# A change to a kernel

A Trainium2 kernel in raw Bass. Each change is traced through the code before it is run; then its result is given, and at the end why.

## The inputs

From the reference program:

~~~python
kernel_name = 'mk_xattn_seq_d2_seqx_r8_c1c2a3'
~~~

The reference program's inputs, by name, type and shape:

~~~text
x: float32 [128, 64, 160]
ctx_2048: float32 [128, 64, 256]
L0_xattn_Wq: float32 [160, 160]
L0_xattn_Wk: float32 [160, 256]
L0_xattn_Wv: float32 [160, 256]
L0_xattn_Wk_ip: float32 [160, 256]
L0_xattn_Wv_ip: float32 [160, 256]
L0_xattn_Wo: float32 [160, 160]
L0_xattn_bo: float32 [160]
L1_xattn_a1_wq: float32 [160, 1280]
L1_xattn_a1_wk: float32 [160, 1280]
L1_xattn_a1_wv: float32 [160, 1280]
L1_xattn_a1_wo: float32 [1280, 160]
L1_xattn_a1_bo: float32 [160]
L1_xattn_a2_wq: float32 [160, 1280]
L1_xattn_a2_wk: float32 [256, 1280]
L1_xattn_a2_wv: float32 [256, 1280]
L1_xattn_a2_wo: float32 [1280, 160]
L1_xattn_a2_bo: float32 [160]
L1_xattn_ff_w1: float32 [160, 1280]
L1_xattn_ff_b1: float32 [1280]
L1_xattn_ff_w2: float32 [640, 160]
L1_xattn_ff_b2: float32 [160]
L1_xattn_ln1_g: float32 [160]
L1_xattn_ln1_b: float32 [160]
L1_xattn_ln2_g: float32 [160]
L1_xattn_ln2_b: float32 [160]
L1_xattn_ln3_g: float32 [160]
L1_xattn_ln3_b: float32 [160]
~~~

## The kernel

This version passes the check below. Parts that the changes do not touch are left out, as marked.

~~~python
from contextlib import ExitStack
import numpy as np
from concourse import mybir
import concourse.bass as bass
F32 = mybir.dt.float32
F32R = mybir.dt.float32r
ALU = mybir.AluOpType
ACT = mybir.ActivationFunctionType
AX = mybir.AxisListType
P = 128
SEQS, SEQ, DIM, CTX = 128, 64, 160, 256
TOKENS = SEQS * SEQ
TILES = 4
GROUP = TILES * P
GROUPS = TOKENS // GROUP
REM = DIM - P
COPIES = P // REM
# ... lines 18 to 23 left out
FF_CHUNKS = FF // P
# ... lines 25 to 27 left out
def real(g):
    return not (isinstance(g, int) and g < 0)
# ... lines 30 to 36 left out
class Loads:
    def __init__(self, nc):
        self.staged = [nc.alloc_semaphore(f"w_staged{i}") for i in range(2)]
        self.rounded = nc.alloc_semaphore("w_rounded")
        self.split = nc.alloc_semaphore("w_split")
        self.loaded = nc.alloc_semaphore("w_loaded")
        self.arrivals, self.jobs, self.plain = [0, 0], 0, 0
    def plain_loads(self, sp, tiles):
        for tile, source in tiles:
            sp.dma_start(tile, source).then_inc(self.loaded, 16)
# ... lines 47 to 61 left out
class Splitter:
    TIMES = [(0, s) for s in range(4, UNITS)] + [(g, s) for g in (1, GROUPS - 1) for s in range(UNITS)]
    def __init__(self, nc, ctx, tag, loads, jobs):
        self.loads, self.jobs, self.first = loads, jobs, loads.jobs
        self.stage = [ctx.enter_context(nc.sbuf_tensor(f"{tag}_stage{i}", [P, PIECE], F32)) for i in range(2)]
        self.arrived = []
# ... lines 68 to 72 left out
    def load(self, act, n):
        if n < len(self.jobs):
            source, hi, lo = self.jobs[n]
            if n >= 2:
                act.wait_ge(self.loads.split, self.first + n - 1)
            act.dma_start(self.stage[n % 2][:, 0:source.shape[1]], source).then_inc(self.loads.staged[n % 2], 16)
    def round_hi(self, act, n):
# ... lines 80 to 83 left out
        act.wait_ge(self.loads.staged[n % 2], self.arrived[n])
        act.activation(hi, self.stage[n % 2][:, 0:source.shape[1]], ACT.Copy).then_inc(self.loads.rounded, 1)
    def rest_lo(self, dve, n):
# ... lines 87 to 95 left out
        part.then_inc(self.loads.split, 1)
    def at(self, body, step, split):
        if isinstance(body, int) and (body, step) in self.TIMES:
# ... lines 99 to 101 left out
def row(v):
    return v.rearrange("(a n) -> a n", a=1).broadcast_to([P, v.shape[0]])
class Softmax:
    def __init__(self, nc, ctx, tag):
        def sem(name):
            return nc.alloc_semaphore(f"{tag}_{name}")
        def sb(name, shape):
            return ctx.enter_context(nc.sbuf_tensor(f"{tag}_{name}", shape, F32))
        def pb(name):
            return ctx.enter_context(nc.psum_tensor(f"{tag}_{name}", [P, 512], F32))
# ... lines 112 to 131 left out
        self.normed = sem("normed")
# ... lines 133 to 137 left out
    def constants(self, dve):
        for b in range(2):
            for c in range(2):
                dve.memset(self.own[b * 64:(b + 1) * 64, c:c + 1], float(b == c)).then_inc(self.set, 1)
        dve.wait_ge(self.set, 4)
# ... lines 143 to 149 left out
    def shift(self, dve, g, u):
# ... lines 151 to 153 left out
        if real(g2):
            dve.wait_ge(self.normed, g2 * UNITS + u2 + 1)
        dve.tensor_tensor(self.e[r][:], s, self.top[:, r, :].unsqueeze(2).broadcast_to([P, BLOCKS, 64]),
                          ALU.subtract).then_inc(self.shifted, 1)
    def add_up(self, dve, g, u):
        dve.wait_ge(self.exped, g * UNITS + u + 1)
        dve.tensor_reduce(self.total[:, u % 2, :], self.e[u % 2][:], axis=AX.X, op=ALU.add).then_inc(self.summed, 1)
# ... lines 161 to 163 left out
    def make_factor(self, dve, g, u):
# ... lines 165 to 167 left out
        if real(g2):
            dve.wait_ge(self.normed, g2 * UNITS + u2 + 1)
        dve.tensor_tensor(self.factor[:, r, :, :], self.inverse[:, r, :].unsqueeze(2).broadcast_to([P, BLOCKS, 2]),
                          self.own[:].unsqueeze(1).broadcast_to([P, BLOCKS, 2]), ALU.mult).then_inc(self.factored, 1)
# ... lines 172 to 193 left out
    def normalise(self, pool, g, u):
        r = u % 2
        g2, u2 = back(g, u, 2)
        pool.wait_ge(self.factored, g * UNITS + u + 1)
        if real(g2):
            pool.wait_ge(self.transposed, 2 * (g2 * UNITS + u2 + 1))
        pool.tensor_tensor(self.prob[r][:].rearrange("p k (b j) -> p k b j", b=2),
                           self.e[r][:].unsqueeze(2).broadcast_to([P, BLOCKS, 2, 64]),
                           self.factor[:, r, :, :].unsqueeze(3).broadcast_to([P, BLOCKS, 2, 64]),
                           ALU.mult).then_inc(self.normed, 1)
    def transpose(self, pe, identity, g, u):
        pe.wait_ge(self.normed, g * UNITS + u + 1)
        g1, u1 = back(g, u, 1)
        for half, copied in enumerate((self.copied_a, self.copied_b)):
            if real(g1):
                pe.wait_ge(copied, g1 * UNITS + u1 + 1)
            for k in range(4):
                last = pe.transpose(self.turned[half][:, k * P:(k + 1) * P],
                                    self.prob[u % 2][:, 4 * half + k, :], identity[:])
            last.then_inc(self.transposed, 1)
class Norm:
    def __init__(self, nc, ctx, tag):
        def sem(name):
            return nc.alloc_semaphore(f"{tag}_{name}")
        def sb(name, shape, dt=F32):
            return ctx.enter_context(nc.sbuf_tensor(f"{tag}_{name}", shape, dt))
        self.x = sb("x", [P, TILES, DIM])
        self.xr = sb("xr", [P, TILES, DIM])
        self.xo = sb("xo", [P, TILES, DIM])
        self.hat = sb("hat", [P, TILES, DIM])
        self.n = sb("n", [P, TILES, 2 * P])
        self.stats = sb("stats", [P, TILES, 6])
        self.mv = sb("mv", [P, TILES, 2])
        self.rstd = sb("rstd", [P, TILES])
# ... lines 228 to 234 stand in the diff
        self.again = sem("again")
        self.stored = sem("stored")
# ... lines 237 to 246 left out
        self.split = sem("split")
        self.resid = sem("resid")
        self.multiplied = sem("multiplied")
        self.added = sem("added")
    def constants(self, pool):
# ... lines 252 to 269 stand in the diff
                dve.wait_ge(self.hatted, TILES * g)
                dve.wait_ge(self.veps, g)
        dve.bn_stats(self.stats[:, t, :], self.x[:, t, :]).then_inc(self.stat, 1)
        dve.wait_ge(self.stat, TILES * g + t + 1)
# ... lines 274 to 279 stand in the diff
        pool.tensor_tensor(self.rstd[:], self.mv[:, :, 1], self.eps[:], ALU.add).then_inc(self.veps, 1)
# ... lines 281 to 286 stand in the diff
            if real(g - 1):
                dve.wait_ge(self.ready, 2 * g)
# ... lines 289 to 316 stand in the diff
               .then_inc(self.split, 1)
        else:
# ... lines 319 to 338 stand in the diff
        def sb(name, shape, dt=F32):
# ... lines 340 to 348 stand in the diff
        sm = Softmax(nc, ctx, tag + "_sm")
        queries = [sb(f"queries{i}", [P, GROUP]) for i in range(2)]
# ... lines 351 to 362 left out
        if cross:
# ... lines 364 to 366 left out
            c_arrived = sem("c_arrived")
# ... lines 368 to 374 left out
        block = ctx.enter_context(nc.Block())
        @block.sync
        def _(sp):
            def load_ctx(g):
                if real(g - 1):
                    sp.wait_ge(c_turned, 2 * g)
# ... lines 381 to 410 stand in the diff
                        sm.normalise(pool, g - 1, UNITS - 1)
                    elif u1 >= 0 and front:
# ... lines 413 to 421 stand in the diff
        def _(act):
            def queries_in(g, s):
                g2, u2 = back(g, s, 2)
                act.wait_ge(q_out, g * UNITS + s + 1)
                if real(g2):
# ... lines 427 to 474 left out
            over_groups(act, body)
        @block.vector
# ... lines 477 to 487 stand in the diff
                        sm.shift(dve, *back(g, s, 1))
# ... lines 489 to 493 left out
                    if s == 0 and front and cross:
# ... lines 495 to 510 left out
                    if s == 4 and tail:
                        ln.add(dve, sm.y, g - 1, 1)
                        ln.add(dve, sm.y, g - 1, 2)
# ... lines 514 to 517 left out
                    if s > 0 and (front if s >= 3 else tail):
# ... lines 519 to 528 stand in the diff
            over_groups(dve, body)
        @block.tensor
        def _(pe):
# ... lines 532 to 538 stand in the diff
                parts = [(q_hi[:, 0, cols], ln.hi[:, 0, :]), (q_lo[:, 0, cols], ln.hi[:, 0, :]),
                         (q_hi[:, 0, cols], ln.lo[:]), (q_rem[:, cols], ln.hi[:, 1, :])]
                for n, (w, moving) in enumerate(parts):
                    last = pe.matmul(bank[:], w, moving, start=n == 0, stop=n == len(parts) - 1)
                last.then_inc(q_out, 1)
            def project_keys(g, u):
# ... lines 545 to 557 left out
                for n, (w, moving) in enumerate(parts):
                    last = pe.matmul(bank[:], w, moving, start=n == 0, stop=n == len(parts) - 1)
                last.then_inc(k_out, 1)
            def project_values(g, s):
                pe.wait_ge(q_in, g * UNITS + s + 1)
                for i, (t, c0, n) in enumerate(v_slots[s]):
# ... lines 564 to 571 left out
                    for k, (w, moving) in enumerate(parts):
                        last = pe.matmul(sm.proj[s % 2][:, i * n:(i + 1) * n], w, moving,
                                         start=k == 0, stop=k == len(parts) - 1)
                last.then_inc(v_out, 1)
            def score(g, u):
# ... lines 577 to 582 left out
                for t in range(TILES):
                    for b in range(2):
                        seq = 2 * t + b
                        last = pe.matmul(sm.scores[u % 2][b * 64:(b + 1) * 64, t * P:(t + 1) * P],
                                         queries[u % 2][:, seq * 64:(seq + 1) * 64], keys[u % 2][:, seq, :],
                                         start=True, stop=True)
                last.then_inc(sm.scored, 1)
            def times_values(g, u):
# ... lines 591 to 596 left out
                for t in range(TILES):
                    for h in range(2):
                        head = 2 * u + h
                        last = pe.matmul(sm.out[h * 64:(h + 1) * 64, t * P:(t + 1) * P],
                                         values[:, t, head * 64:(head + 1) * 64], sm.probT[u % 2][:, 2 * t + h, :],
                                         start=True, stop=True)
# ... lines 603 to 612 stand in the diff
                last.then_inc(ln.multiplied, 1)
            def turn(g, part):
                if real(g - 1):
# ... lines 616 to 620 left out
                ln.transpose(pe, identity, sm.proj, g, part)
# ... lines 622 to 630 stand in the diff
            def body(g, front, tail, ahead):
# ... lines 632 to 637 stand in the diff
                        score(*back(g, s, 1))
                    if s == 0 and front:
                        for part in range(2):
                            turn(g, part)
                        if cross:
# ... lines 643 to 658 left out
                    if s > 0 and (front if s >= 3 else tail):
                        sm.transpose(pe, identity, *back(g, s, 3))
# ... lines 661 to 664 left out
                    if s == 4 and tail:
# ... lines 666 to 676 stand in the diff
        def sb(name, shape, dt=F32):
            return ctx.enter_context(nc.sbuf_tensor(f"{tag}_{name}", shape, dt))
        def pb(name):
            return ctx.enter_context(nc.psum_tensor(f"{tag}_{name}", [P, 512], F32))
# ... lines 681 to 689 stand in the diff
        hidden = sb("hidden", [P, FF_CHUNKS, GROUP])
# ... lines 691 to 697 left out
        block = ctx.enter_context(nc.Block())
        @block.sync
# ... lines 700 to 723 stand in the diff
                    ln.affine(pool, g + 1)
                if front:
                    ln.residual(pool, g)
# ... lines 727 to 730 left out
        def _(act):
            def body(g, front, tail, ahead):
                if front:
                    for part in range(2):
                        ln.round_hi(act, banks, g, part)
                    for j in range(FF_CHUNKS):
                        g2, j2 = chunk_back(g, j, 2) if j >= 2 else (g - 1, FF_CHUNKS - 1)
                        act.wait_ge(g_out, g * FF_CHUNKS + j + 1)
                        if real(g2):
                            act.wait_ge(gated, g2 * FF_CHUNKS + j2 + 1)
                        act.activation(gate[j % 2][:], psg[j % 2][:], ACT.Gelu,
                                       bias=b1_sb[:, FF_CHUNKS + j:FF_CHUNKS + j + 1]).then_inc(gelued, 1)
            act.wait_ge(loads.loaded, loaded)
            over_groups(act, body)
# ... lines 745 to 755 stand in the diff
                if ahead:
                    for t in range(TILES):
                        ln.statistics(dve, g + 1, t)
                if tail:
                    for t in range(TILES):
                        ln.add(dve, psy[t % 2], g - 1, t)
                for j in range(FF_CHUNKS):
                    if front:
                        dve.wait_ge(gelued, g * FF_CHUNKS + j + 1)
                        dve.wait_ge(a_out, g * FF_CHUNKS + j + 1)
                        dve.scalar_tensor_tensor(hidden[:, j, :], psa[j % 2][:], b1_sb[:, j:j + 1], gate[j % 2][:],
                                                 ALU.add, ALU.mult).then_inc(gated, 1)
                    if ahead and j == 0:
                        for t in range(TILES):
                            ln.normalise(dve, g + 1, t)
            dve.wait_ge(loads.loaded, loaded)
            over_groups(dve, body)
        @block.tensor
        def _(pe):
# ... lines 775 to 796 stand in the diff
                            if real(g2):
# ... lines 798 to 801 left out
                            for n, (w, moving) in enumerate(parts):
                                last = pe.matmul(bank[:], w, moving, start=n == 0, stop=n == len(parts) - 1)
# ... lines 804 to 810 stand in the diff
    def pair_and_quad(u):
# ... lines 812 to 815 left out
    x_in = x_dram.rearrange("(g t p) c -> g p t c", t=TILES, p=P)
    ctx_in = ctx_dram.rearrange("(g t p) c -> g p t c", t=TILES, p=P)
    x_out = out_dram.rearrange("(g t p) c -> g p t c", t=TILES, p=P)
    with ExitStack() as ctx:
        def sem(name):
            return nc.alloc_semaphore(f"{tag}_{name}")
        def sb(name, shape, dt=F32):
            return ctx.enter_context(nc.sbuf_tensor(f"{tag}_{name}", shape, dt))
        (q_hi, q_lo, q_rem), (k_hi, k_lo, _) = weights.parts
# ... lines 825 to 833 stand in the diff
        splitter = Splitter(nc, ctx, tag, loads, following.jobs)
# ... lines 835 to 842 stand in the diff
        c_hi, c_lo = sb("c_hi", [P, 2, GROUP], F32R), sb("c_lo", [P, 2, GROUP], F32R)
        queries = sb("queries", [P, 2, GROUP])
        keys = sb("keys", [P, 2, GROUP])
# ... lines 846 to 852 stand in the diff
        split = sem("split")
# ... lines 854 to 857 left out
        v_out, v_in = sem("v_out"), sem("v_in")
# ... lines 859 to 866 stand in the diff
            engine.wait_ge(k_in, 2 * g + (1 if u < 8 else 2))
            if real(g2):
                engine.wait_ge(sm.scored, g2 * UNITS + u2 + 1)
            seqs = keys[:, q // 4, tp * pair:(tp + 1) * pair].rearrange("p (b j) -> p b j", j=64)
            engine.tensor_tensor(diagonal[u % 2][:], seqs.unsqueeze(2).broadcast_to([P, 4, 4, 64]),
                                 mask_sb[:, q, :].unsqueeze(1).unsqueeze(3).broadcast_to([P, 4, 4, 64]),
# ... lines 873 to 875 left out
        def _(sp):
            def load(g):
                if real(g - 1):
                    sp.wait_ge(spread, 2 * g)
                sp.dma_start(x[:], x_in[g]).then_inc(arrived, 16)
                if real(g - 1):
                    sp.wait_ge(turned, 4 * g)
                sp.dma_start(c_x[:], ctx_in[g]).then_inc(c_arrived, 16)
            def body(g, front, tail, ahead):
                if isinstance(g, int) and g == 0:
                    load(0)
                    loads.plain_loads(sp, plain)
# ... lines 888 to 903 stand in the diff
                pool.wait_ge(rounded, 4 * g + 3 + c)
# ... lines 905 to 907 left out
            def body(g, front, tail, ahead):
                if isinstance(g, int) and g == 0:
                    context_lo(0, 0)
                    context_lo(0, 1)
                for s in range(UNITS):
                    if s in (7, 8) and ahead:
                        context_lo(g + 1, s - 7)
                    if front and s + 1 in pools:
                        diagonal_keys(pool, g, s + 1)
# ... lines 917 to 925 stand in the diff
            def spread_x(g):
                act.wait_ge(arrived, 16 * (g + 1))
                if real(g - 1):
                    act.wait_ge(turned, 4 * (g - 1) + 2)
                act.activation(xn[:, :, 0:P], x[:, :, 0:P], ACT.Copy).then_inc(spread, 1)
                act.activation(xn[:, :, P:2 * P].rearrange("p t (c r) -> p t c r", c=COPIES),
                                 x[:, :, P:DIM].unsqueeze(2).broadcast_to([P, TILES, COPIES, REM]), ACT.Copy).then_inc(spread, 1)
# ... lines 933 to 939 left out
            def values_in(g, tp):
# ... lines 941 to 945 left out
                for h in range(4):
                    last = act.activation(
# ... lines 948 to 950 left out
                    last.then_inc(v_in, 1)
# ... lines 952 to 962 left out
            def body(g, front, tail, ahead):
# ... lines 964 to 971 left out
                for s in range(UNITS):
# ... lines 973 to 987 left out
                    if s == 8 and ahead:
# ... lines 989 to 992 left out
                    for at, c in ((2, 0), (4, 1)):
# ... lines 994 to 1000 stand in the diff
        @block.vector
        def _(dve):
            sm.constants(dve)
            dve.wait_ge(loads.loaded, loaded)
            def rest_lo(g, part):
                dve.wait_ge(rounded, 4 * g + part + 1)
                if part == 0:
                    dve.tensor_tensor(lo[:], sm.proj[0][:], hi[:, 0, :].bitcast(F32), ALU.subtract).then_inc(split, 1)
# ... lines 1009 to 1021 stand in the diff
                        own.rest_lo(dve, n)
# ... lines 1023 to 1025 left out
                for s in range(UNITS):
                    if s == 6 and ahead:
# ... lines 1028 to 1035 left out
                    if front if s >= 1 else tail:
                        sm.shift(dve, *back(g, s, 1))
# ... lines 1038 to 1044 stand in the diff
                        rest_lo(g + 1, 0)
                    if s == 9 and ahead:
# ... lines 1047 to 1050 left out
        def _(pe):
            def turn(g, part):
# ... lines 1053 to 1057 left out
                else:
                    pe.wait_ge(c_arrived, 16 * (g + 1))
                    pe.wait_ge(split, 2 * g + part - 1)
                for t in range(TILES):
                    cols = slice((part % 2) * P, (part % 2 + 1) * P)
                    source = xn[:, t, cols] if part < 2 else c_x[:, t, cols]
                    last = pe.transpose(bank[:, t * P:(t + 1) * P], source, identity[:])
                last.then_inc(turned, 1)
            def project_queries(g, c):
                cols = slice(c * P, (c + 1) * P)
                if c == 0:
                    pe.wait_ge(split, 2 * g + 2)
# ... lines 1070 to 1074 left out
                for n, (w, moving) in enumerate(parts):
                    last = pe.matmul(sm.proj[0][:], w, moving, start=n == 0, stop=n == len(parts) - 1)
                last.then_inc(q_out, 1)
            def project_keys(g, c):
# ... lines 1079 to 1086 left out
                for n, (w, moving) in enumerate(parts):
                    last = pe.matmul(sm.proj[1][:], w, moving, start=n == 0, stop=n == len(parts) - 1)
                last.then_inc(k_out, 1)
            def project_values(g, tp):
                pe.wait_ge(k_in if tp else q_in, 2 * g + 2)
                for i in range(2):
                    t = 2 * tp + i
                    for c in range(2):
                        last = pe.matmul(sm.proj[tp][:, i * DIM:(i + 1) * DIM], c_t[:, c, t * P:(t + 1) * P],
                                         wv_sb[:, c, :], start=c == 0, stop=c == 1)
                last.then_inc(v_out, 1)
            def score(g, u):
# ... lines 1099 to 1105 left out
                for i in range(2):
                    for b in range(2):
                        first = (2 * tp + i) * P + b * 64
                        last = pe.matmul(sm.scores[u % 2][b * 64:(b + 1) * 64, i * 256:(i + 1) * 256],
                                         queries[:, q // 4, first:first + 64],
                                         diagonal[u % 2][:, 2 * i + b, :, :], start=True, stop=True)
                last.then_inc(sm.scored, 1)
            def times_values(g, u):
# ... lines 1114 to 1121 left out
                for i in range(2):
                    for h in range(4):
                        head = 4 * h + q if q < 4 else 16 + h
                        last = pe.matmul(sm.out[32 * h:32 * h + 32, col + i * P:col + (i + 1) * P],
                                         values[:, 2 * tp + i, head, :], sm.probT[u % 2][:, 4 * i + h, :],
                                         start=u in (0, 8) and i == 0, stop=q >= 3, skip_group_check=True)
                last.then_inc(sm.valued, 1)
# ... lines 1129 to 1139 stand in the diff
                    for part in range(4):
                        turn(0, part)
                    pe.wait_ge(loads.split, own.first + len(own.jobs))
                    project_queries(0, 0)
                    project_keys(0, 0)
                for s in range(UNITS):
# ... lines 1146 to 1162 left out
                    if s == 7 and ahead:
                        project_queries(g + 1, 0)
                    if s == 8 and ahead:
                        project_keys(g + 1, 0)
            over_groups(pe, body)
def build(nc, a, out):
    with ExitStack() as ctx, ExitStack() as self_ctx, ExitStack() as ff_ctx, ExitStack() as cross_ctx:
# ... lines 1170 to 1190 stand in the diff
        out[:w.shape[0], :w.shape[1]] = w
        return out
    def stacked(w):
        return np.concatenate([w[:P]] + [w[P:]] * COPIES)
    get = {k: np.asarray(v) for k, v in inputs.items()}
    a = {"x": get["x"].reshape(TOKENS, DIM), "ctx": get["ctx_2048"].reshape(TOKENS, CTX)}
    a["ip_wq"] = stacked(padded(get["L0_xattn_Wq"].T, DIM, 2 * P))
    a["ip_wk"] = padded(get["L0_xattn_Wk"].T, CTX, 2 * P)
    a["ip_wv"] = get["L0_xattn_Wv"].T
    wo = get["L0_xattn_Wo"].T
# ... lines 1201 to 1224 left out
~~~

## The check

Each version is built for the chip and then run in the instruction-level simulator with its race detector on. The run must end, and the outputs must be finite and agree with the reference within bounds. A version can fail by a data race, a semaphore race, a deadlock, NaN or inf, wrong values, a read of memory that it has not written, or a refusal by the build. The simulator fills memory that was never written with NaN and refuses most reads of bytes that still belong to an earlier tile. The race detector takes semaphore waits and drains, with what follows from them, as order. Queue order serves between TensorE's matmuls and transposes, except in the row-tile case below; on another engine it does not order a compute instruction's write after an earlier compute instruction's read, whatever the distance. It also counts as data races, when nothing orders them, two engines on one PSUM bank and 32-partition quadrant, reads included; two matmuls from different row tiles of one tiling mode into one bank and quadrant; and two Pool instructions in which different Q7 cores both read or both write the same 16 partitions, the cores being counted from each operand's start partition. A wait on an engine's compute instruction covers its earlier compute instructions. Most reads of SBUF or PSUM bytes last written under another tensor's name are refused, padding included.

## Change 1, to the kernel above

~~~diff
--- before.py
+++ after.py
@@ -228,7 +228,10 @@
         self.power = sb("power", [P, TILES])
         self.eps = sb("eps", [P, TILES])
         self.ahead = sb("ahead", [P, 1])
-        self.gain, self.shift, self.bias = sb("gain", [P, DIM]), sb("shift", [P, DIM]), sb("bias", [P, DIM])
+        self.gains = [sb(f"gain{i}", [P, DIM]) for i in range(2)]
+        self.shifts = [sb(f"shift{i}", [P, DIM]) for i in range(2)]
+        self.bias = sb("bias", [P, DIM])
+        self.phase, self.normed, self.done = 0, -GROUPS, 0
         self.hi = sb("hi", [P, 2, GROUP], F32R)
         self.lo = sb("lo", [P, GROUP], F32R)
         self.arrived = sem("arrived")
@@ -252,18 +255,27 @@
         pool.memset(self.power[:], -0.5).then_inc(self.set, 1)
         pool.memset(self.eps[:], EPS).then_inc(self.set, 1)
         pool.wait_ge(self.set, 2)
-    def load(self, sp, x_in, g):
+    def next_phase(self):
+        self.phase, self.normed, self.done = self.phase + 1, self.normed + GROUPS, self.done + GROUPS
+    def vectors(self, phase, gain, shift):
+        return [(self.gains[phase % 2][:], row(gain)), (self.shifts[phase % 2][:], row(shift))]
+    def load(self, sp, x_in, g, n):
+        g = g + self.normed
+        sp.wait_ge(self.stored, 16 * (g + 1))
         if real(g - 1):
             sp.wait_ge(self.hatted, TILES * g)
-        sp.dma_start(self.x[:], x_in[g]).then_inc(self.arrived, 16)
+        sp.dma_start(self.x[:], x_in[n]).then_inc(self.arrived, 16)
     def load_again(self, sp, x_in, g):
-        if real(g - 1):
-            sp.wait_ge(self.added, TILES * g)
+        if self.normed >= 0:
+            sp.wait_ge(self.stored, 16 * (g + self.normed + 1))
+        if real(g + self.done - 1):
+            sp.wait_ge(self.added, TILES * (g + self.done))
         sp.dma_start(self.xr[:], x_in[g]).then_inc(self.again, 16)
     def store(self, sp, x_out, g):
-        sp.wait_ge(self.added, TILES * (g + 1))
+        sp.wait_ge(self.added, TILES * (g + self.done + 1))
         sp.dma_start(x_out[g], self.xo[:]).then_inc(self.stored, 16)
     def statistics(self, dve, g, t):
+        g = g + self.normed
         if t == 0:
             dve.wait_ge(self.arrived, 16 * (g + 1))
             if real(g - 1):
@@ -274,6 +286,7 @@
         dve.memset(self.ahead[:], 0.0)
         dve.bn_aggr(self.mv[:, t, :], self.stats[:, t, :]).then_inc(self.var, 1)
     def inverse_root(self, pool, g):
+        g = g + self.normed
         pool.wait_ge(self.var, TILES * (g + 1))
         if real(g - 1):
             pool.wait_ge(self.hatted, TILES * g)
@@ -281,6 +294,7 @@
         pool.wait_ge(self.veps, g + 1)
         pool.tensor_tensor(self.rstd[:], self.rstd[:], self.power[:], ALU.pow).then_inc(self.root, 1)
     def normalise(self, dve, g, t):
+        g = g + self.normed
         if t == 0:
             dve.wait_ge(self.root, g + 1)
             dve.wait_ge(self.var, TILES * (g + 1))
@@ -289,28 +303,34 @@
         dve.tensor_scalar(self.hat[:, t, :], self.x[:, t, :], self.mv[:, t, 0:1], self.rstd[:, t:t + 1],
                           ALU.subtract, ALU.mult).then_inc(self.hatted, 1)
     def affine(self, pool, g):
+        which = (self.phase + (isinstance(g, int) and g == GROUPS)) % 2
+        gain, shift = self.gains[which], self.shifts[which]
+        g = g + self.normed
         pool.wait_ge(self.hatted, TILES * (g + 1))
-        pool.tensor_tensor(self.hat[:], self.hat[:], self.gain[:].unsqueeze(1).broadcast_to([P, TILES, DIM]),
+        pool.tensor_tensor(self.hat[:], self.hat[:], gain[:].unsqueeze(1).broadcast_to([P, TILES, DIM]),
                            ALU.mult).then_inc(self.gained, 1)
         pool.wait_ge(self.gained, g + 1)
         if real(g - 1):
             pool.wait_ge(self.turned, 2 * g)
         pool.tensor_tensor(self.n[:, :, 0:P], self.hat[:, :, 0:P],
-                           self.shift[:, 0:P].unsqueeze(1).broadcast_to([P, TILES, P]), ALU.add)\
+                           shift[:, 0:P].unsqueeze(1).broadcast_to([P, TILES, P]), ALU.add)\
             .then_inc(self.ready, 1)
         pool.tensor_tensor(self.n[:, :, P:2 * P].rearrange("p t (c r) -> p t c r", c=COPIES),
                            self.hat[:, :, P:DIM].unsqueeze(2).broadcast_to([P, TILES, COPIES, REM]),
-                           self.shift[:, P:DIM].unsqueeze(1).unsqueeze(1).broadcast_to([P, TILES, COPIES, REM]),
+                           shift[:, P:DIM].unsqueeze(1).unsqueeze(1).broadcast_to([P, TILES, COPIES, REM]),
                            ALU.add).then_inc(self.ready, 1)
     def transpose(self, pe, identity, banks, g, part):
+        g = g + self.normed
         pe.wait_ge(self.ready, 2 * g + 2)
         for t in range(TILES):
             last = pe.transpose(banks[part][:, t * P:(t + 1) * P], self.n[:, t, part * P:(part + 1) * P], identity[:])
         last.then_inc(self.turned, 1)
     def round_hi(self, act, banks, g, part):
+        g = g + self.normed
         act.wait_ge(self.turned, 2 * g + part + 1)
         act.activation(self.hi[:, part, :], banks[part][:], ACT.Copy).then_inc(self.rounded, 1)
     def rest_lo(self, dve, banks, g, part):
+        g = g + self.normed
         dve.wait_ge(self.rounded, 2 * g + part + 1)
         if part == 0:
             dve.tensor_tensor(self.lo[:], banks[0][:], self.hi[:, 0, :].bitcast(F32), ALU.subtract)\
@@ -319,20 +339,23 @@
             dve.tensor_tensor(self.hi[64:P, 1, :], banks[1][64:P, :], self.hi[64:P, 1, :].bitcast(F32),
                               ALU.subtract).then_inc(self.split, 1)
     def residual(self, pool, g):
+        g = g + self.done
         pool.wait_ge(self.again, 16 * (g + 1))
         pool.tensor_tensor(self.xr[:], self.xr[:], self.bias[:].unsqueeze(1).broadcast_to([P, TILES, DIM]),
                            ALU.add).then_inc(self.resid, 1)
     def add(self, dve, bank, g, t):
+        g = g + self.done
         dve.wait_ge(self.multiplied, TILES * g + t + 1)
         if t == 0:
             dve.wait_ge(self.resid, g + 1)
             if real(g - 1):
                 dve.wait_ge(self.stored, 16 * g)
         dve.tensor_tensor(self.xo[:, t, :], bank[:, 0:DIM], self.xr[:, t, :], ALU.add).then_inc(self.added, 1)
-def attention(nc, tag, loads, weights, following, x_dram, ctx_dram, out_dram, identity, wo, bo, gain, shift):
+def attention(nc, tag, loads, ln, weights, following, x_dram, ctx_dram, out_dram, identity, wo, bo, next_vectors):
     cross = ctx_dram is not None
     x_in = x_dram.rearrange("(g t p) c -> g p t c", t=TILES, p=P)
     x_out = out_dram.rearrange("(g t p) c -> g p t c", t=TILES, p=P)
+    ln.next_phase()
     with ExitStack() as ctx:
         def sem(name):
             return nc.alloc_semaphore(f"{tag}_{name}")
@@ -340,9 +363,8 @@
             return ctx.enter_context(nc.sbuf_tensor(f"{tag}_{name}", shape, dt))
         (q_hi, q_lo, q_rem), (k_hi, k_lo, k_rem), (v_hi, v_lo, v_rem) = weights.parts
         wo_sb = sb("wo", [P, UNITS, DIM])
-        ln = Norm(nc, ctx, tag + "_ln")
-        plain = [(ln.gain[:], row(gain)), (ln.shift[:], row(shift)), (ln.bias[:], row(bo)),
-                 (wo_sb[:], wo.rearrange("(u p) c -> p u c", p=P))]
+        plain = ln.vectors(ln.phase + 1, *next_vectors) \
+            + [(ln.bias[:], row(bo)), (wo_sb[:], wo.rearrange("(u p) c -> p u c", p=P))]
         loads.plain += 16 * len(plain)
         loaded = loads.plain
         splitter = Splitter(nc, ctx, tag, loads, following.jobs)
@@ -381,30 +403,26 @@
                 sp.dma_start(c_x[:], ctx_in[g]).then_inc(c_arrived, 16)
             def body(g, front, tail, ahead):
                 if isinstance(g, int) and g == 0:
-                    ln.load(sp, x_in, 0)
                     if cross:
                         load_ctx(0)
                     loads.plain_loads(sp, plain)
                 if ahead:
-                    ln.load(sp, x_in, g + 1)
+                    ln.load(sp, x_in, g + 1, g + 1)
                     if cross:
                         load_ctx(g + 1)
                 if tail:
                     ln.store(sp, x_out, g - 1)
                 if front:
                     ln.load_again(sp, x_in, g)
+                if isinstance(g, int) and g == GROUPS - 1:
+                    ln.load(sp, x_out, GROUPS, 0)
             over_groups(sp, body)
-            sp.wait_ge(ln.stored, 16 * GROUPS)
         @block.gpsimd
         def _(pool):
-            ln.constants(pool)
             pool.wait_ge(loads.loaded, loaded)
             for i in range(2):
                 pool.memset(keys[i][:], 0.0).then_inc(zeros, 1)
             def body(g, front, tail, ahead):
-                if isinstance(g, int) and g == 0:
-                    ln.inverse_root(pool, 0)
-                    ln.affine(pool, 0)
                 for s in range(UNITS):
                     u1 = s - 1
                     if u1 < 0 and tail:
@@ -413,9 +431,9 @@
                         sm.normalise(pool, g, u1)
                     if s == 2 and tail:
                         ln.residual(pool, g - 1)
-                    if s == 6 and ahead:
+                    if s == 6 and front:
                         ln.inverse_root(pool, g + 1)
-                    if s == 8 and ahead:
+                    if s == 8 and front:
                         ln.affine(pool, g + 1)
             over_groups(pool, body)
         @block.scalar
@@ -477,11 +495,6 @@
         def _(dve):
             sm.constants(dve)
             def body(g, front, tail, ahead):
-                if isinstance(g, int) and g == 0:
-                    for t in range(TILES):
-                        ln.statistics(dve, 0, t)
-                    for t in range(TILES):
-                        ln.normalise(dve, 0, t)
                 for s in range(UNITS):
                     if front if s >= 1 else tail:
                         sm.maximum(dve, *back(g, s, 1))
@@ -519,10 +532,10 @@
                         sm.copy_b(dve, *back(g, s, 3))
                     if s == 4 and tail:
                         ln.add(dve, sm.y, g - 1, 3)
-                    if ahead and s in (5, 6):
+                    if front and s in (5, 6):
                         for t in (2 * (s - 5), 2 * (s - 5) + 1):
                             ln.statistics(dve, g + 1, t)
-                    if ahead and s in (7, 8):
+                    if front and s in (7, 8):
                         for t in (2 * (s - 7), 2 * (s - 7) + 1):
                             ln.normalise(dve, g + 1, t)
                     splitter.at(g, s, lambda n: splitter.rest_lo(dve, n))
@@ -532,7 +545,7 @@
             def project_queries(g, u):
                 cols, bank = slice(u * P, (u + 1) * P), sm.proj[u % 2]
                 if u == 0:
-                    pe.wait_ge(ln.split, 2 * g + 2)
+                    pe.wait_ge(ln.split, 2 * (g + ln.normed) + 2)
                 else:
                     pe.wait_ge(k_in_a, g * UNITS + u)
                     pe.wait_ge(k_in_b, g * UNITS + u)
@@ -603,10 +616,7 @@
                 last.then_inc(sm.valued, 1)
             def project_out(g, t):
                 pe.wait_ge(o_in, g * UNITS + UNITS)
-                if t > 0:
-                    pe.wait_ge(ln.added, TILES * g + t)
-                elif real(g - 2):
-                    pe.wait_ge(ln.added, TILES * g)
+                pe.wait_ge(ln.added, TILES * (g + ln.done) + t)
                 for u in range(UNITS):
                     last = pe.matmul(sm.y[:, 0:DIM], outs[:, u, t * P:(t + 1) * P], wo_sb[:, u, :],
                                      start=u == 0, stop=u == UNITS - 1)
@@ -622,9 +632,9 @@
             def turn_context(g, c):
                 pe.wait_ge(c_arrived, 16 * (g + 1))
                 if c == 1:
-                    pe.wait_ge(ln.split, 2 * g + 2)
-                elif real(g - 2):
-                    pe.wait_ge(ln.added, TILES * (g - 1))
+                    pe.wait_ge(ln.split, 2 * (g + ln.normed) + 2)
+                else:
+                    pe.wait_ge(ln.added, TILES * (g + ln.done - 1))
                 for t in range(TILES):
                     last = pe.transpose(c_bank[c][:, t * P:(t + 1) * P], c_x[:, t, c * P:(c + 1) * P], identity[:])
                 last.then_inc(c_turned, 1)
@@ -632,6 +642,8 @@
                 for s in range(UNITS):
                     if s > 0 and front:
                         project_queries(g, s)
+                    if s == 4 and isinstance(g, int) and g == 1:
+                        pe.wait_ge(loads.loaded, loaded)
                     if s == 4 and tail:
                         project_out(g - 1, 0)
                     if front if s >= 1 else tail:
@@ -666,11 +678,11 @@
                         project_out(g - 1, 3)
                     if s == 4 and front:
                         times_values(g, 0)
-            pe.wait_ge(loads.loaded, loaded)
             over_groups(pe, body)
-def feed_forward(nc, tag, loads, weights, x_dram, out_dram, identity, b1, w2, b2, gain, shift):
+def feed_forward(nc, tag, loads, ln, weights, x_dram, out_dram, identity, b1, w2, b2):
     x_in = x_dram.rearrange("(g t p) c -> g p t c", t=TILES, p=P)
     x_out = out_dram.rearrange("(g t p) c -> g p t c", t=TILES, p=P)
+    ln.next_phase()
     with ExitStack() as ctx:
         def sem(name):
             return nc.alloc_semaphore(f"{tag}_{name}")
@@ -681,9 +693,7 @@
         w_hi, w_lo, w_rem = weights.parts[0]
         w2_sb = sb("w2", [P, FF_CHUNKS, DIM])
         b1_sb = sb("b1", [P, 2 * FF_CHUNKS])
-        ln = Norm(nc, ctx, tag + "_ln")
-        plain = [(ln.gain[:], row(gain)), (ln.shift[:], row(shift)), (ln.bias[:], row(b2)), (b1_sb[:], b1),
-                 (w2_sb[:], w2.rearrange("(c p) n -> p c n", p=P))]
+        plain = [(b1_sb[:], b1), (ln.bias[:], row(b2)), (w2_sb[:], w2.rearrange("(c p) n -> p c n", p=P))]
         loads.plain += 16 * len(plain)
         loaded = loads.plain
         gate = [sb(f"gate{i}", [P, GROUP]) for i in range(2)]
@@ -700,24 +710,19 @@
         def _(sp):
             def body(g, front, tail, ahead):
                 if isinstance(g, int) and g == 0:
-                    ln.load(sp, x_in, 0)
                     loads.plain_loads(sp, plain)
                 if ahead:
-                    ln.load(sp, x_in, g + 1)
+                    ln.load(sp, x_in, g + 1, g + 1)
                 if tail:
                     ln.store(sp, x_out, g - 1)
                 if front:
                     ln.load_again(sp, x_in, g)
             over_groups(sp, body)
-            sp.wait_ge(ln.stored, 16 * GROUPS)
+            sp.wait_ge(ln.stored, 16 * (GROUPS + ln.done))
         @block.gpsimd
         def _(pool):
-            ln.constants(pool)
             pool.wait_ge(loads.loaded, loaded)
             def body(g, front, tail, ahead):
-                if isinstance(g, int) and g == 0:
-                    ln.inverse_root(pool, 0)
-                    ln.affine(pool, 0)
                 if ahead:
                     ln.inverse_root(pool, g + 1)
                 if ahead:
@@ -745,11 +750,6 @@
         @block.vector
         def _(dve):
             def body(g, front, tail, ahead):
-                if isinstance(g, int) and g == 0:
-                    for t in range(TILES):
-                        ln.statistics(dve, 0, t)
-                    for t in range(TILES):
-                        ln.normalise(dve, 0, t)
                 if front:
                     for part in range(2):
                         ln.rest_lo(dve, banks, g, part)
@@ -775,22 +775,19 @@
             def body(g, front, tail, ahead):
                 if front:
                     if real(g - 1):
-                        pe.wait_ge(ln.split, 2 * g)
+                        pe.wait_ge(ln.split, 2 * (g + ln.normed))
                     for part in range(2):
                         ln.transpose(pe, identity, banks, g, part)
                 if tail:
                     pe.wait_ge(gated, g * FF_CHUNKS)
                     for t in range(TILES):
-                        if t >= 2:
-                            pe.wait_ge(ln.added, TILES * (g - 1) + t - 1)
-                        elif not isinstance(g, int) or g > 1:
-                            pe.wait_ge(ln.added, TILES * (g - 1))
+                        pe.wait_ge(ln.added, TILES * (g - 1 + ln.done) + max(t - 1, 0))
                         for j in range(FF_CHUNKS):
                             last = pe.matmul(psy[t % 2][:, 0:DIM], hidden[:, j, t * P:(t + 1) * P], w2_sb[:, j, :],
                                              start=j == 0, stop=j == FF_CHUNKS - 1)
                         last.then_inc(ln.multiplied, 1)
                 if front:
-                    pe.wait_ge(ln.split, 2 * g + 2)
+                    pe.wait_ge(ln.split, 2 * (g + ln.normed) + 2)
                     for j in range(FF_CHUNKS):
                         g2, j2 = (g, j - 2) if j >= 2 else (g - 1, FF_CHUNKS - 1)
                         for bank, c, done in ((psg[j % 2], FF_CHUNKS + j, g_out), (psa[j % 2], j, a_out)):
@@ -804,7 +801,8 @@
                             last.then_inc(done, 1)
             pe.wait_ge(loads.loaded, loaded)
             over_groups(pe, body)
-def ip_attention(nc, tag, loads, weights, following, x_dram, ctx_dram, out_dram, identity, eye, mask, wv, wo, bo):
+def ip_attention(nc, tag, loads, ln, weights, following, x_dram, ctx_dram, out_dram, identity, eye, mask, wv, wo, bo,
+                 next_vectors):
     quads, pair = 5, 2 * P
     pools = (1, 5)
     out_steps = (5, 6, 7, 9)
@@ -825,9 +823,9 @@
         wv_sb = sb("wv", [P, 2, DIM])
         wo_sb = sb("wo", [P, 2, DIM])
         mask_sb = sb("mask", [P, quads, 4])
-        bias = sb("bias", [P, DIM])
-        plain = [(identity[:], eye), (mask_sb[:], mask), (bias[:], row(bo)),
-                 (wv_sb[:], wv.rearrange("(c p) n -> p c n", p=P)), (wo_sb[:], wo.rearrange("(c p) n -> p c n", p=P))]
+        plain = [(identity[:], eye), (mask_sb[:], mask), (ln.bias[:], row(bo)),
+                 (wv_sb[:], wv.rearrange("(c p) n -> p c n", p=P)), (wo_sb[:], wo.rearrange("(c p) n -> p c n", p=P))] \
+            + ln.vectors(ln.phase + 1, *next_vectors)
         loads.plain += 16 * len(plain)
         loaded = loads.plain
         own = Splitter(nc, ctx, tag + "_own", loads, weights.jobs)
@@ -835,8 +833,6 @@
         sm = Softmax(nc, ctx, tag + "_sm")
         x = sb("x", [P, TILES, DIM])
         xn = sb("xn", [P, TILES, 2 * P])
-        xr = sb("xr", [P, TILES, DIM])
-        xo = sb("xo", [P, TILES, DIM])
         hi, lo = sb("hi", [P, 2, GROUP], F32R), sb("lo", [P, GROUP], F32R)
         c_x = sb("c_x", [P, TILES, CTX])
         c_t = sb("c_t", [P, 2, GROUP])
@@ -846,7 +842,7 @@
         diagonal = [sb(f"diagonal{i}", [P, 4, 4, 64]) for i in range(2)]
         values = sb("values", [P, TILES, HEADS, 32])
         outs = sb("outs", [P, 2, GROUP])
-        arrived, again, stored, c_arrived = sem("arrived"), sem("again"), sem("stored"), sem("c_arrived")
+        arrived, c_arrived = sem("arrived"), sem("c_arrived")
         spread = sem("spread")
         turned = sem("turned")
         rounded = sem("rounded")
@@ -859,8 +855,6 @@
         masked_v, masked_g = sem("masked_v"), sem("masked_g")
         zeros = sem("zeros")
         o_in = sem("o_in")
-        resid = sem("resid")
-        multiplied, added = sem("multiplied"), sem("added")
         def diagonal_keys(engine, g, u):
             tp, q = pair_and_quad(u)
             g2, u2 = back(g, u, 2)
@@ -888,16 +882,15 @@
                 if ahead:
                     load(g + 1)
                 if tail:
-                    sp.wait_ge(added, TILES * g)
-                    sp.dma_start(x_out[g - 1], xo[:]).then_inc(stored, 16)
+                    ln.store(sp, x_out, g - 1)
                 if front:
-                    if real(g - 1):
-                        sp.wait_ge(added, TILES * g)
-                    sp.dma_start(xr[:], x_in[g]).then_inc(again, 16)
+                    ln.load_again(sp, x_in, g)
+                if isinstance(g, int) and g == GROUPS - 1:
+                    ln.load(sp, x_out, GROUPS, 0)
             over_groups(sp, body)
-            sp.wait_ge(stored, 16 * GROUPS)
         @block.gpsimd
         def _(pool):
+            ln.constants(pool)
             pool.memset(values[:], 0.0).then_inc(zeros, 1)
             pool.wait_ge(loads.loaded, loaded)
             def context_lo(g, c):
@@ -917,9 +910,11 @@
                     if front if s >= 2 else tail:
                         sm.normalise(pool, *back(g, s, 2))
                     if s == 2 and tail:
-                        pool.wait_ge(again, 16 * g)
-                        pool.tensor_tensor(xr[:], xr[:], bias[:].unsqueeze(1).broadcast_to([P, TILES, DIM]),
-                                           ALU.add).then_inc(resid, 1)
+                        ln.residual(pool, g - 1)
+                    if isinstance(g, int) and g == GROUPS - 1 and s == 6:
+                        ln.inverse_root(pool, GROUPS)
+                    if isinstance(g, int) and g == GROUPS - 1 and s == 8:
+                        ln.affine(pool, GROUPS)
             over_groups(pool, body)
         @block.scalar
         def _(act):
@@ -994,7 +989,7 @@
                         if s == at and tail:
                             act.wait_ge(sm.valued, (g - 1) * UNITS + 8 + 2 * c)
                             if c == 0 and real(g - 2):
-                                act.wait_ge(multiplied, TILES * (g - 1))
+                                act.wait_ge(ln.multiplied, TILES * (g - 1))
                             act.activation(outs[:, c, :], sm.out[:], ACT.Copy).then_inc(o_in, 1)
                     splitter.at(g, s, lambda n: splitter.round_hi(act, n))
             over_groups(act, body)
@@ -1009,13 +1004,6 @@
                 else:
                     dve.tensor_tensor(hi[64:P, 1, :], sm.proj[1][64:P, :], hi[64:P, 1, :].bitcast(F32),
                                       ALU.subtract).then_inc(split, 1)
-            def add(g, t):
-                dve.wait_ge(multiplied, TILES * g + t + 1)
-                if t == 0:
-                    dve.wait_ge(resid, g + 1)
-                    if real(g - 1):
-                        dve.wait_ge(stored, 16 * g)
-                dve.tensor_tensor(xo[:, t, :], sm.y[:, 0:DIM], xr[:, t, :], ALU.add).then_inc(added, 1)
             def body(g, front, tail, ahead):
                 if isinstance(g, int) and g == 0:
                     for n in range(len(own.jobs)):
@@ -1038,7 +1026,13 @@
                     if behind:
                         sm.make_factor(dve, *back(g, s, 2))
                     if s in out_steps and tail:
-                        add(g - 1, out_steps.index(s))
+                        ln.add(dve, sm.y, g - 1, out_steps.index(s))
+                    if isinstance(g, int) and g == GROUPS - 1 and s in (5, 6):
+                        for t in (2 * (s - 5), 2 * (s - 5) + 1):
+                            ln.statistics(dve, GROUPS, t)
+                    if isinstance(g, int) and g == GROUPS - 1 and s in (7, 8):
+                        for t in (2 * (s - 7), 2 * (s - 7) + 1):
+                            ln.normalise(dve, GROUPS, t)
                     if front and s < 9 and s + 1 not in pools:
                         diagonal_keys(dve, g, s + 1)
                     if s == 5 and ahead:
@@ -1129,11 +1123,11 @@
             def project_out(g, t):
                 pe.wait_ge(o_in, 2 * g + 2)
                 if t > 0 or real(g - 1):
-                    pe.wait_ge(added, TILES * g + t)
+                    pe.wait_ge(ln.added, TILES * g + t)
                 for c in range(2):
                     last = pe.matmul(sm.y[:, 0:DIM], outs[:, c, t * P:(t + 1) * P], wo_sb[:, c, :],
                                      start=c == 0, stop=c == 1)
-                last.then_inc(multiplied, 1)
+                last.then_inc(ln.multiplied, 1)
             def body(g, front, tail, ahead):
                 if isinstance(g, int) and g == 0:
                     pe.wait_ge(loads.loaded, loaded)
@@ -1170,21 +1164,21 @@
         identity = ctx.enter_context(nc.sbuf_tensor("identity_sb", [P, P], F32))
         loads = Loads(nc)
         x1, x2, x3 = (nc.dram_tensor(f"x{n}", [TOKENS, DIM], F32).ap() for n in (1, 2, 3))
+        ln = Norm(nc, ctx, "ln")
         self_w = Weights(nc, self_ctx, "self", "right", [(a["a1_wq"], 1), (a["a1_wk"], 1), (a["a1_wv"], 1)])
         with ExitStack() as ip_ctx:
             ip_w = Weights(nc, ip_ctx, "ip", "left", [(a["ip_wq"], 1), (a["ip_wk"], 0)])
-            ip_attention(nc, "ip", loads, ip_w, self_w, a["x"], a["ctx"], x1, identity, a["identity"], a["mask"],
-                         a["ip_wv"], a["ip_wo"], a["ip_bo"])
+            ip_attention(nc, "ip", loads, ln, ip_w, self_w, a["x"], a["ctx"], x1, identity, a["identity"], a["mask"],
+                         a["ip_wv"], a["ip_wo"], a["ip_bo"], (a["ln1_g"], a["ln1_b"]))
         cross_w = Weights(nc, cross_ctx, "cross", "left", [(a["a2_wq"], 1), (a["a2_wk"], 0), (a["a2_wv"], 0)])
-        attention(nc, "self", loads, self_w, cross_w, x1, None, x2, identity, a["a1_wo"], a["a1_bo"],
-                  a["ln1_g"], a["ln1_b"])
+        attention(nc, "self", loads, ln, self_w, cross_w, x1, None, x2, identity, a["a1_wo"], a["a1_bo"],
+                  (a["ln2_g"], a["ln2_b"]))
         self_ctx.close()
         ff_w = Weights(nc, ff_ctx, "ff", "right", [(a["ff_w1"], 1)])
-        attention(nc, "cross", loads, cross_w, ff_w, x2, a["ctx"], x3, identity, a["a2_wo"], a["a2_bo"],
-                  a["ln2_g"], a["ln2_b"])
+        attention(nc, "cross", loads, ln, cross_w, ff_w, x2, a["ctx"], x3, identity, a["a2_wo"], a["a2_bo"],
+                  (a["ln3_g"], a["ln3_b"]))
         cross_ctx.close()
-        feed_forward(nc, "ff", loads, ff_w, x3, out, identity, a["ff_b1"], a["ff_w2"], a["ff_b2"],
-                     a["ln3_g"], a["ln3_b"])
+        feed_forward(nc, "ff", loads, ln, ff_w, x3, out, identity, a["ff_b1"], a["ff_w2"], a["ff_b2"])
 def layout(inputs):
     def padded(w, rows, cols):
         out = np.zeros((rows, cols), w.dtype)
~~~

### Trace

1. Hunks in order.
 - `Norm.__init__`: `gains`, `shifts` become pairs; counters `phase`, `normed`, `done`.
 - `next_phase`, `vectors`, `load`, `load_again`, `store`: indices offset by `normed` or `done`; new waits on `stored`.
 - `statistics`, `inverse_root`, `normalise`, `affine`, `transpose`, `round_hi`, `rest_lo`: index plus `normed`; `residual`, `add`: plus `done`.
 - `attention`: shared `ln`; group 0 of the norm leaves the body; group GROUPS (the next phase's group 0) is done in body GROUPS-1; the final `stored` wait is removed; PE's wait on `loaded` moves to g 1, s 4.
 - `feed_forward`: same sharing; the final wait becomes `16 * (GROUPS + ln.done)`.
 - `ip_attention`: own `xr`, `xo`, `bias` and semaphores replaced by those of `ln`; SP, Pool and DVE get the norm of group GROUPS.
 - `build`: one `Norm` in the outer context.

2. Numbers. TOKENS = 128 * 64 = 8192, GROUP = 512, so GROUPS = 16. `normed, done` are (-16, 0) in ip, (0, 16) in self, (16, 32) in cross, (32, 48) in ff.

3. Do the loads read stored data? In ip, `ln.load(sp, x_out, GROUPS, 0)` gives index 0 and waits `stored` >= 16, the store of x1 group 0. In self, load(1) waits `stored` >= 32 and `hatted` >= 4, and load(7) waits 128. Self's load of index 16 waits 272, its own first store. Cross index 16 + n matches self's store n. `load_again` in self waits 16 * (g + 1), in cross 16 * (g + 17). Two stores could share `stored` in flight, but `add` at t 0 waits `stored` >= 16 * g before the next `xo` write, so they are serial. DRAM order closes.

4. Which gain is read? ip loads pair 1 with ln1, and `affine(pool, GROUPS)` takes (0 + 1) % 2 = 1. Self uses pair 1 for groups 1 to 15, loads ln2 into pair 0 and uses it for group 16. Cross uses pair 0, then pair 1 with ln3, which ff keeps using. Pool waits `loads.loaded` before any of these, so each read follows its load. `eps` and `power` come from `ln.constants(pool)`, now called in ip before the first `inverse_root`.

5. PE waits in attention. `project_out(0, 0)` in self waits `added` >= 64, all of ip's adds; cross starts at 128. `turn_context(0, 0)` in cross waits 124, already reached. ff at g 1 waits 4 * 48 = 192, cross's last add, then +1 at t 2 and +2 at t 3, which frees `psy[t % 2]`. `wo_sb` is first read in `project_out(0, 0)` in body 1 at s 4, just behind the moved wait. These counts close.

6. Does the group-GROUPS norm in attention have its data in time? SP in body 15 runs store(14), load_again(15), then the new load. The first two wait for group 14's four adds. DVE makes those at s 4 (`ln.add(dve, sm.y, g - 1, 3)` is the last), and statistics begin at s 5. The adds precede the wait on `arrived`, so SP can advance.

7. Is the same true in ip, where the adds sit elsewhere? SP's body in ip:
 - `if tail: ln.store(sp, x_out, g - 1)`, which for g 15 waits `added` >= 4 * (14 + 0 + 1) = 60;
 - `if front: ln.load_again(sp, x_in, g)`, which for g 15 waits `added` >= 60 as well;
 - `if isinstance(g, int) and g == GROUPS - 1: ln.load(sp, x_out, GROUPS, 0)`, the first increment of `ln.arrived` anywhere.
 The `stored` >= 16 wait of that load is long met. What holds it back is the pair of waits on 60 ahead of it on SP.

8. Who raises `added` to 60? After group 13 it is 56. Group 14's adds are made by DVE in body 15: `if s in out_steps and tail: ln.add(dve, sm.y, g - 1, out_steps.index(s))`, with `out_steps = (5, 6, 7, 9)`. So t 0 comes at s 5, t 1 at s 6, t 2 at s 7 and t 3 at s 9. The value 60 needs DVE to reach s 9 of body 15.

9. What does DVE meet before s 9? At s 5, right after add(14, 0), the new lines call `ln.statistics(dve, GROUPS, 0)`. There g = 16 - 16 = 0 and t = 0, so `dve.wait_ge(self.arrived, 16 * (g + 1))` waits for 16. `added` stands at 57 at most.

10. Can another path raise `arrived`? `ln.load` is called in ip only on that last SP line. ip's own `arrived` is a different semaphore, `sem("arrived")` under the ip tag. SP's waits run in its program order, so the load cannot overtake store(14). Could another engine add? `added` is incremented only in `Norm.add`, called in ip only by DVE, further down the same stream. Hence SP waits for DVE's s 9, and DVE at s 5 waits for SP's load: a closed cycle.

11. Could the omitted `over_groups` undo it? `tail` in body 15 must hold, since group 14's tail work is there. If body 15 were not traced with an int g, the load would be absent along with the statistics, and self's `ln.transpose` would wait for `ready` without end. Either reading stops.

12. Remaining places. Pool at s 6 of body 15 would wait on `var` >= 4 and stops behind DVE. Legality: the new operands are SBUF fp32 tensors of the shapes used before, and no Pool instruction gains a PSUM operand. Space: `Norm` now also lives during ip, about 23.9 KB per partition against the 5.8 KB removed there; self gains 1280 bytes. The complete sums depend on lines left out, so no refusal is shown.

13. Weighing. Index offsets, gain pairs and DRAM order hold. In attention the late load is fed by adds at s 4. In ip the last add of group 14 is at s 9, behind a DVE wait at s 5 for a load that SP queues behind that add. The cycle holds on every schedule, and no race or wrong value is shown before it. The forecast is a hang in ip's body 15.

Verdict before the run: it deadlocks (chance of passing: 3 in 100).

### Result

The version deadlocked.

~~~text
DeadlockException: Deadlock detected!
simulate(): machine quiescent with 12 timeline(s) still parked — deadlock:
  Core 0: DVE waits for SP, SP waits for DVE.
  The program has branches, so an instruction said to be still to come may never run.
  Core 0: DVE is stuck at I-1798 (BNStats, kernel.py:284): ln_arrived (Sem105) is 0 and must be >= 16. SP I-120 (DMACopy, kernel.py:267) would add 16, but comes 2 instructions after I-116, where SP is stuck; 11 more instructions would add to it.
  Core 0: SP is stuck at I-116 (DMACopy, kernel.py:276): ln_added (Sem121) is 57 and must be >= 60. DVE I-1826 (TensorTensor, kernel.py:353) would add 1, but comes 18 instructions after I-1798, where DVE is stuck; 54 more instructions would add to it.
  Core 0: PE is stuck at I-3219 (EventSemaphore, just before kernel.py:1103): ip_masked_v (Sem149) is 124 and must be >= 125. DV
~~~

## Trying a fix

Step 10 found this cycle. DVE's `BNStats` needs `ln_arrived` (0, wants 16); SP, whose load would add it, stands in `store` with `ln_added` at 57, wanting 60. The repair must issue ip's late load ahead of that wait. PE's cut line is no part of the cycle.

~~~diff
--- before.py
+++ after.py
@@ -882,10 +882,10 @@
                 if ahead:
                     load(g + 1)
+                if isinstance(g, int) and g == GROUPS - 1:
+                    ln.load(sp, x_out, GROUPS, 0)
                 if tail:
                     ln.store(sp, x_out, g - 1)
                 if front:
                     ln.load_again(sp, x_in, g)
-                if isinstance(g, int) and g == GROUPS - 1:
-                    ln.load(sp, x_out, GROUPS, 0)
             over_groups(sp, body)
         @block.gpsimd
~~~

The load now waits only for `stored` >= 16, met by group 0's store, and nothing else in ip uses `ln.x`. Pool's `var` wait at s 6 needs only DVE's s 6, and its `hatted` wait at s 8 only DVE's s 8; the matching `normed` waits are met earlier. No count changes. The risk lies in later phases, not yet run: a left-out wait in `attention` on a shared semaphore without its offset would race. Chance of passing: 77 in 100.

The patched version passed the check.

The run confirms that the cycle is gone and that no fault showed in the later phases; the patched version was not run on a chip. The patch cures the fault by reordering SP's stream, adds no wait and gives up nothing of the change. The forecast's "nothing else in ip uses `ln.x`" is false: `ln.statistics` and `ln.normalise` for `GROUPS` read it there, after `arrived` >= 16. Its risk about `attention` was a guess at left-out lines. Its "The repair must issue ip's late load ahead of that wait" is too strict: moving ip's norm work on DVE and Pool behind the add at s 9 would break this cycle too (not run).

## Why change 1 failed

The deciding rule comes from the code: each engine meets its waits in program order, and here each one's wait is met only by a later instruction of the other.

In the starting kernel ip did no norm work, and the self block computed group 0's norm itself, from a load at the head of SP's stream.

A chip would hang too: the Trainium skill's page on debugging hangs names unsatisfiable semaphore waits as a cause (not run).

The trace in hindsight. The forecast before the run was right. Steps 7 to 10 decided it.

Step 12 is false in one place: "Pool at s 6 of body 15 would wait on `var` >= 4". In ip's Pool body `sm.normalise(pool, *back(g, s, 2))` comes before `ln.inverse_root(pool, GROUPS)`. At s 6 it needs the factor of group 15, unit 4, which DVE makes at its own s 6, beyond the stuck point. Pool therefore likely parks on `factored` first.

Step 11 rests on the left-out `over_groups`; the message settles that body 15 was traced with the new load and statistics. The patched version's pass shows no space refusal, which step 12 left open.

To carry over. When a change makes an engine wait for a load, check that no wait queued ahead of that load needs, directly or through another engine, work that the waiting engine does only after its own wait. Check each block separately, since the add steps may differ.
